# Attention, gated experts, Mamba scan and routed experts over eight batches

A Trainium2 kernel in raw Bass, and a series of changes to it. Each change is traced through the code, then its result is given.

Eight batches pass through two layers. The "A" steps of batch `b + 1` (attention, first expert layer, Mamba projections) are dealt between the "F" steps of batch `b` (state scan, routed experts, output), so each compute engine runs `body("A", -1, 1)`, seven `body("AF", b, par)` calls and `body("F", NB - 1, 1)`. Tensors that cross from A to F, such as `bc3`, `delta`, `du` and `xn1T`, have two halves chosen by `par`, while matmul results go through two shared PSUM banks `work` and the PSUM tensors `facc`, `yacc`, `Bps` and `Cps`. The engines are ordered by hand-written semaphores whose targets in the bodies grow linearly with `b`; `filled` and `emptied` name a step's place in `JOBS` or `IN_BANK`. `Link` orders instructions within one engine and raises a fixed count per body, topped up by `end()`.

## The inputs

The reference program's inputs, by name, type and shape:

~~~text
L0_attn_x: float32 [8, 512, 128]
L0_attn_Wq: float32 [128, 128]
L0_attn_bq: float32 [128]
L0_attn_Wk: float32 [128, 128]
L0_attn_bk: float32 [128]
L0_attn_Wv: float32 [128, 128]
L0_attn_bv: float32 [128]
L0_ffn_gate: float32 [128, 8]
L0_ffn_W1: float32 [8, 128, 256]
L0_ffn_b1: float32 [8, 256]
L0_ffn_W2: float32 [8, 256, 128]
L0_ffn_b2: float32 [8, 128]
L1_attn_norm_w: float32 [128]
L1_attn_in_proj_w: float32 [512, 128]
L1_attn_conv_w: float32 [256, 4]
L1_attn_conv_b: float32 [256]
L1_attn_x_proj_w: float32 [40, 256]
L1_attn_dt_proj_w: float32 [256, 8]
L1_attn_dt_proj_b: float32 [256]
L1_attn_A_log: float32 [256, 16]
L1_attn_D: float32 [256]
L1_attn_out_proj_w: float32 [128, 256]
L1_ffn_centroids: float32 [8, 128]
L1_ffn_gamma: float32 [8, 128]
L1_ffn_beta: float32 [8, 128]
L1_ffn_W1: float32 [8, 512, 128]
L1_ffn_b1: float32 [8, 512]
L1_ffn_W2: float32 [8, 128, 512]
L1_ffn_b2: float32 [8, 128]
~~~

## The kernel

This version passes the check below. Parts that the changes do not touch are left out, as marked.

~~~python
from contextlib import ExitStack
import numpy as np
import concourse.bass as bass
from concourse import mybir
F32 = mybir.dt.float32
BF16 = mybir.dt.bfloat16
ALU = mybir.AluOpType
ACT = mybir.ActivationFunctionType
AX = mybir.AxisListType
NB, T, D = 8, 512, 128
NT = T // 128
E = 8
H0, H1 = 256, 512
NCH = {"A": E * H0 // 128, "F": E * H1 // 128}
DI, NS, TAPS, RANK = 256, 16, 4, 8
NH = DI // 128
STEPS = NS * NH
EPS = 1e-5
LAG = 3
BANKS = 2
def chunk_steps(group):
    per = NCH[group] // E
    out = []
    for c in range(NCH[group] + LAG):
        if c < NCH[group]:
            if c % per == 0:
                out.append(("gb", c // per))
            out.append(("h", c))
        if c >= LAG:
            out.append(("m", c - LAG))
    return out
A_STEPS = ([("ln0", 0), ("xT", 0), ("gl", 0), ("q", 0), ("k", 0), ("v", 0)] + [("s", i) for i in range(NT)]
# ... lines 33 to 35 left out
F_STEPS = ([("sc", 0), ("oh", 0), ("b2", 0)] + chunk_steps("F") + [("fe", 0), ("ft", 0), ("silu", 0)])
NO_BANK = {"ln0", "gate", "b2", "m", "silu", "ln1", "fe"}
COST = {"h": 9, "m": 9, "gb": 3, "q": 9, "k": 9, "v": 9, "s": 9, "o": 9, "xi": 9, "z": 9, "bc": 18, "dt": 18,
        "dl": 9, "b2": 9}
def cost(step):
    return COST.get(step[0], 3)
def merged():
    out = []
    for g, steps in (("F", F_STEPS), ("A", A_STEPS)):
        total, at = sum(cost(s) for s in steps), 0
        for s in steps:
            out.append((at / total, g, s))
            at += cost(s)
    out.sort(key=lambda x: x[0])
    return [(g, s) for _, g, s in out]
ORDER = merged()
def slots(groups):
    run = [(g, s) for g, s in ORDER if g in groups]
    total, at = sum(cost(s) for _, s in run), 0
    out = [[] for _ in range(STEPS)]
    for g, s in run:
        out[min(STEPS - 1, at * STEPS // total)].append((g, s))
        at += cost(s)
    return out
JOBS = {g: [s for gg, s in ORDER if gg == g and s[0] not in NO_BANK] for g in "AF"}
JOBS["C"] = [("op", 0)]
BANK = {}
# ... lines 63 to 66 left out
IN_BANK = {g: [[s for s in JOBS[g] if BANK[g, s] == k] for k in range(BANKS)] for g in "AFC"}
LINKS = {("dve", "A"): 60, ("dve", "F"): 10, ("pool", "A"): 24, ("pool", "F"): 4, ("pool", "C"): 4,
         ("act", "A"): 12, ("act", "F"): 4}
CONSTS = {
    "ident": np.eye(128, dtype=np.float32),
    "rowsel": np.tile(np.eye(32, dtype=np.float32), (3, 1)),
    "first": np.tile(np.arange(E, 0, -1, dtype=np.float32), (128, NT, 1)).reshape(128, NT * E),
}
def build(nc, ins, out):
    nc.disable_value_cache = True
    ctx = ExitStack()
    with ctx:
        def sb(name, shape, dt=F32):
            return ctx.enter_context(nc.sbuf_tensor(name, shape, dt))
        def sem(name):
            return ctx.enter_context(nc.semaphore(name))
        W = {}
# ... lines 84 to 93 left out
        b1f = sb("b1f", [128, NCH["F"]])
        ident = W["ident"]
        x_tok = sb("x_tok", [128, 2, NT, D])
        stats = sb("stats", [128, NT, 6])
        mv = sb("mv", [128, NT, 2])
        ve = sb("ve", [128, NT])
        rstd = sb("rstd", [128, NT])
        xnT = sb("xnT", [128, T])
        qkv = sb("qkv", [128, 5, T])
        qT, kT = qkv[:, 0], qkv[:, 1]
        v_tok, xn_tok, s_tok = (qkv[:, k].rearrange("p (i d) -> p i d", i=NT) for k in (2, 3, 4))
        hT = qkv[:, 1]
        ab, rl = qkv[:, 0:NH], qkv[:, NH:2 * NH]
        nmax = sb("nmax", [128, NT])
        rsum = sb("rsum", [128, NT])
        rs = sb("rs", [128, NT])
        prob = sb("prob", [128, NT, T])
        se = prob[:, 0]
        tmp, ht_tok = (prob[:, k].rearrange("p (i d) -> p i d", i=NT) for k in (1, 2))
        rest = prob[0:96, 3]
        cv, ec = prob[:, 0:NH], prob[:, NH:2 * NH]
        probT = sb("probT", [128, NT, T])
        g0T = probT[:, 0]
        zr, ez = probT[:, 0:NH], probT[:, NH:2 * NH]
        gm = sb("gm", [128, NT])
        gr = sb("gr", [128, NT])
# ... lines 120 to 147 left out
        ohB = sb("ohB", [E, T], BF16)
        fT = sb("fT", [128, T])
        r1 = fT[:].rearrange("p (i d) -> p i d", i=NT)
        g1 = sb("g1", [128, NT, D])
        dA = sb("dA", [128, 4, T])
        st = sb("st", [128, 4, T])
        Cs = sb("Cs", [128, 2, T])
        ot = sb("ot", [128, NT, D])
        work = [ctx.enter_context(nc.psum_tensor(f"work{k}", [128, T], F32)) for k in range(BANKS)]
        facc = {g: ctx.enter_context(nc.psum_tensor("facc" + g, [128, T], F32)) for g in "AF"}
        yacc = [ctx.enter_context(nc.psum_tensor(f"yacc{h}", [128, T], F32)) for h in range(NH)]
        Bps = ctx.enter_context(nc.psum_tensor("Bps", [128, T], F32))
        Cps = ctx.enter_context(nc.psum_tensor("Cps", [128, T], F32))
        loads = {k: sem("load_" + k) for k in ("small", "ffn0", "mamba", "ffn1")}
        ready = {g: sem("ready" + g) for g in "AFC"}
        free = {g: [sem(f"free{g}{k}") for k in range(BANKS)] for g in "AFC"}
        chain = {k: sem("chain_%s_%s" % k) for k in LINKS}
        prep_act, prep_pe, prep_dve = sem("prep_act"), sem("prep_pe"), sem("prep_dve")
        sig = {n: sem(n) for n in (
            "x_in", "stats", "mean0", "rstd0", "xn0", "smax", "g_in", "g_exp", "g_rep", "g_hi", "g_split", "hot",
            "siluA_e", "g0T", "t_sg", "x1", "mean1", "rstd1", "xn1", "ht",
            "cv", "ec", "ec2", "u", "ez2", "zg", "bc_hi", "bc3", "sp", "du",
            "gatedA", "usedA", "accA", "gatedF", "usedF", "fT",
            "a_exp", "alpha", "r1", "siluF_e", "siluF_r", "g1",
            "B_in", "C_in", "C_out", "dA", "dBu", "scan", "P", "y_add", "y_done",
            "yo", "yg", "s1", "ot", "out")}
        def filled(eng, g, step, b):
            eng.wait_ge(ready[g], b * len(JOBS[g]) + JOBS[g].index(step) + 1)
        def emptied(eng, g, step, b):
            k = BANK[g, step]
            eng.wait_ge(free[g][k], b * len(IN_BANK[g][k]) + IN_BANK[g][k].index(step) + 1)
        def bank_free(eng, g, step, b, groups):
            k = BANK[g, step]
            run = [(gg, s) for gg, s in ORDER if gg in groups and BANK.get((gg, s)) == k]
            at = run.index((g, step))
            if at:
                gg, s = run[at - 1]
# ... lines 185 to 190 left out
        def bank(g, step):
            return work[BANK[g, step]]
        def tiles(ap):
            return ap.rearrange("p (i d) -> p i d", i=NT)
        class Link:
            def __init__(self, eng, who, g, b):
                self.eng, self.key, self.b, self.n = eng, (who, g), b, 0
            def __call__(self, ins):
                self.n += 1
                assert self.n <= LINKS[self.key], self.key
                ins.then_inc(chain[self.key], 1)
                self.eng.wait_ge(chain[self.key], self.b * LINKS[self.key] + self.n)
            def end(self):
                if self.n < LINKS[self.key]:
                    self.eng.sem_inc(chain[self.key], LINKS[self.key] - self.n)
        block = ctx.enter_context(nc.Block())
        LOADS = {"small": ["ident", "rowsel", "first", "wqT", "wkT", "wvT", "bq", "bk", "bv", "gate"],
# ... lines 208 to 212 left out
        def _(sp):
            sp.dma_start(x_tok[:, 0], ins["x"][0][0].rearrange("(i p) d -> p i d", p=128)).then_inc(sig["x_in"], 16)
            for part, names in LOADS.items():
                for name in names:
                    sp.dma_start(W[name][:], ins[name][0]).then_inc(loads[part], 16)
            def load(b, par):
                if not isinstance(b, int) or b >= 2:
                    sp.wait_ge(sig["ot"], b - 1)
                sp.dma_start(x_tok[:, par], ins["x"][0][b].rearrange("(i p) d -> p i d", p=128)
                             ).then_inc(sig["x_in"], 16)
            def store(b):
                sp.wait_ge(sig["ot"], b + 1)
                sp.dma_start(out[b].rearrange("(i p) d -> p i d", p=128), ot[:]).then_inc(sig["out"], 16)
            load(1, 1)
            store(0)
            load(2, 0)
            with sp.Fori(0, (NB - 4) // 2) as it:
                for par in (1, 0):
                    store(it * 2 + 2 - par)
                    load(it * 2 + 4 - par, par)
            for b in range(NB - 3, NB):
                store(b)
                if b + 2 < NB:
                    load(b + 2, b % 2)
            sp.wait_ge(sig["out"], 16 * NB)
        @block.tensor
        def _(pe):
            mm = nc.tensor.matmul
            pe.wait_ge(loads["small"], 16 * len(LOADS["small"]))
            pe.wait_ge(prep_dve, 1)
            def a_step(step, b, par, groups):
                g = "A"
                name, i = step
                if name not in NO_BANK:
                    bank_free(pe, g, step, b, groups)
                    w = bank(g, step)
# ... lines 249 to 319 left out
                if last is not None and name not in NO_BANK:
                    last.then_inc(ready[g], 1)
            def expert_step(g, step, b):
                name, i = step
                x = xnT[:] if g == "A" else xn1T[:, f_par[0]]
                w1, w2, b2 = (W[n + g.lower()] for n in ("w1", "w2", "b2"))
                gates = gTf if g == "A" else ohF
                if name == "b2":
                    if g == "A":
                        emptied(pe, g, ("gT", 0), b)
                    else:
                        emptied(pe, g, ("oh", 0), b)
                    pe.wait_ge(sig["accA" if g == "A" else "fT"], b)
                    return mm(facc[g][:], b2[:], gates[:], start=True, stop=False)
                if name == "gb":
                    if g == "A":
                        if i == 0:
                            pe.wait_ge(sig["g_split"], b + 1)
                        return mm(bank(g, step)[:], sel[:, i], g3[:], start=True, stop=True)
                    return mm(bank(g, step)[:], sel[0:E, i], ohB[:], start=True, stop=True)
                if name == "h":
                    return mm(bank(g, step)[:], w1[:, i * 128:(i + 1) * 128], x, start=True, stop=True)
                if name == "m":
                    pe.wait_ge(sig["gated" + g], b * NCH[g] + i + 1)
                    return mm(facc[g][:], w2[:, i * 128:(i + 1) * 128], hid[g][:, i % 4],
                              start=False, stop=(i == NCH[g] - 1)).then_inc(sig["used" + g], 1)
            f_par = [0]
            def f_step(step, b, par, groups):
                g = "F"
                name, i = step
                f_par[0] = par
                if name not in NO_BANK:
                    bank_free(pe, g, step, b, groups)
                    w = bank(g, step)
                if name == "sc":
                    emptied(pe, "A", ("x1T", 0), b)
                    for t in range(NT):
                        last = mm(w[:, t * E:(t + 1) * E], xn1T[:, par, t * 128:(t + 1) * 128], W["centT"][:],
                                  start=True, stop=True)
                elif name == "oh":
                    pe.wait_ge(sig["hot"], b + 1)
                    for t in range(NT):
                        last = nc.tensor.transpose(w[0:E, t * 128:(t + 1) * 128], ohr[:, t], ident[:])
                elif name == "ft":
                    pe.wait_ge(sig["fT"], b + 1)
                    for t in range(NT):
                        last = nc.tensor.transpose(w[:, t * 128:(t + 1) * 128], fT[:, t * 128:(t + 1) * 128], ident[:])
                else:
                    last = expert_step("F", step, b)
                if name not in NO_BANK:
                    last.then_inc(ready[g], 1)
            def spread(n, b, par):
                if n == 0:
                    pe.wait_ge(sig["bc3"], b + 1)
                pe.wait_ge(sig["dBu"], b * STEPS + NH * n)
                mm(Bps[:], sel[:, n], bc3[:, par], start=True, stop=True).then_inc(sig["B_in"], 1)
                pe.wait_ge(sig["C_out"], b * NS + n)
                mm(Cps[:], sel[:, NS + n], bc3[:, par], start=True, stop=True).then_inc(sig["C_in"], 1)
            def add_state(s, b):
                n, h = divmod(s, NH)
                if n == 0:
                    pe.wait_ge(sig["y_done"], b * NH)
                pe.wait_ge(sig["P"], b * STEPS + s + 1)
                mm(yacc[h][:], ident[:], st[:, s % 4], start=(n == 0), stop=(n == NS - 1)).then_inc(sig["y_add"], 1)
            def body(groups, b, par):
                if "F" in groups:
                    spread(0, b, par)
                    deal = slots(groups)
                    for s in range(STEPS):
                        if s % NH == 1 and s // NH + 1 < NS:
                            spread(s // NH + 1, b, par)
                        if s >= 3:
                            add_state(s - 3, b)
                        for g, step in deal[s]:
                            if g == "A":
                                a_step(step, b + 1, 1 - par, groups)
                            else:
                                f_step(step, b, par, groups)
                    for s in range(STEPS - 3, STEPS):
                        add_state(s, b)
                    k = BANK["C", ("op", 0)]
                    if "A" in groups:
                        pe.wait_ge(free["A"][k], (b + 2) * len(IN_BANK["A"][k]))
                    pe.wait_ge(free["F"][k], (b + 1) * len(IN_BANK["F"][k]))
                    pe.wait_ge(sig["yg"], b + 1)
                    for t in range(NT):
                        for h in range(NH):
                            last = mm(work[k][:, t * 128:(t + 1) * 128], du[:, par, h, t * 128:(t + 1) * 128],
                                      W["woutT"][:, h * 128:(h + 1) * 128], start=(h == 0), stop=(h == NH - 1))
                    last.then_inc(ready["C"], 1)
                else:
                    for g, step in ORDER:
                        if g == "A":
                            a_step(step, 0, 0, groups)
            pe.wait_ge(loads["ffn1"], 16 * len(LOADS["ffn1"]))
            for c in range(NCH["F"]):
                last = mm(work[0][:, c:c + 1], W["w1f"][:, c * 128:(c + 1) * 128],
                          W["betaT"][:, c // (H1 // 128):c // (H1 // 128) + 1], start=True, stop=True)
            last.then_inc(prep_pe, 1)
            pe.wait_ge(loads["ffn0"], 16 * len(LOADS["ffn0"]))
            pe.wait_ge(loads["mamba"], 16 * len(LOADS["mamba"]))
            pe.wait_ge(prep_dve, 2)
            body("A", -1, 1)
            body("AF", 0, 0)
            with pe.Fori(0, (NB - 2) // 2) as it:
                body("AF", it * 2 + 1, 1)
                body("AF", it * 2 + 2, 0)
            body("F", NB - 1, 1)
        @block.scalar
        def _(act):
            def go(out, in_, func, **k):
                return nc.scalar.activation(out, in_, func, **k)
            def expert_step(g, step, b):
                name, i = step
                per = NCH[g] // E
                if name == "gb":
                    filled(act, g, step, b)
                    act.wait_ge(sig["gated" + g], b * NCH[g] + (i - 1) * per if i >= 2 else b * NCH[g])
                    go(gbs[g][:, i % 2], bank(g, step)[:], ACT.Copy).then_inc(free[g][BANK[g, step]], 1)
                elif name == "h":
                    filled(act, g, step, b)
                    act.wait_ge(sig["used" + g], b * NCH[g] + i - 3 if i >= 4 else b * NCH[g])
                    bias = W["b1a"] if g == "A" else b1f
                    go(hid[g][:, i % 4], bank(g, step)[:], ACT.Relu, bias=bias[:, i:i + 1]
                       ).then_inc(free[g][BANK[g, step]], 1)
            def split_head(g, step, b, dst, signal):
                filled(act, g, step, b)
                go(dst, bank(g, step)[0:96], ACT.Copy).then_inc(sig[signal], 1)
            def a_step(step, b, par):
# ... lines 449 to 454 left out
                elif name == "xT":
                    filled(act, g, step, b)
                    act.wait_ge(sig["usedA"], b * NCH["A"])
                    go(xnT[:], w[:], ACT.Copy).then_inc(fr, 1)
                elif name == "gl":
                    act.wait_ge(sig["g_in"], b + 1)
                    go(gp[:], gt[:], ACT.Exp).then_inc(sig["g_exp"], 1)
                elif name == "q":
                    filled(act, g, step, b)
                    go(qT, w[:], ACT.Identity, bias=bqs[:], scale=1.0 / D).then_inc(fr, 1)
                elif name == "k":
                    filled(act, g, step, b)
                    go(kT, w[:], ACT.Identity, bias=W["bk"][:]).then_inc(fr, 1)
                elif name == "s":
                    act.wait_ge(sig["smax"], b * NT + i + 1)
                    go(prob[:, i], w[:], ACT.Exp, bias=nmax[:, i:i + 1], accum_out=rsum[:, i:i + 1]).then_inc(fr, 1)
                elif name == "p":
                    filled(act, g, step, b)
                    go(probT[:, i], w[:], ACT.Copy).then_inc(fr, 1)
                elif name == "gT":
                    filled(act, g, step, b)
                    go(gTf[:], w[0:E], ACT.Copy)
                    go(g3[:], w[0:96], ACT.Copy).then_inc(sig["g_hi"], 1)
                elif name == "silu":
                    act.wait_ge(sig["usedA"], (b + 1) * NCH["A"])
                    go(se, facc[g][:], ACT.Exp, scale=-1.0).then_inc(sig["siluA_e"], 1)
                elif name == "x1T":
                    filled(act, g, step, b)
                    go(xn1T[:, par], w[:], ACT.Copy).then_inc(fr, 1)
                elif name == "hT":
                    filled(act, g, step, b)
                    go(hT, w[:], ACT.Copy).then_inc(fr, 1)
                elif name == "xi":
                    filled(act, g, step, b)
                    go(xpad[:, i, TAPS - 1:], w[:], ACT.Copy).then_inc(fr, 1)
                elif name == "z":
                    filled(act, g, step, b)
                    go(zr[:, i], w[:], ACT.Copy)
                    go(ez[:, i], w[:], ACT.Exp, scale=-1.0).then_inc(fr, 1)
                    act.wait_ge(sig["cv"], b * NH + i + 1)
                    go(ec[:, i], cv[:, i], ACT.Exp, scale=-1.0).then_inc(sig["ec"], 1)
                elif name == "bc":
                    split_head(g, step, b, bc3[:, par], "bc_hi")
                elif name == "dt":
                    filled(act, g, step, b)
                    go(dt8[:], w[0:RANK], ACT.Copy).then_inc(fr, 1)
                elif name == "dl":
                    filled(act, g, step, b)
                    go(rl[:, i], w[:], ACT.Relu, bias=W["dtb"][:, i:i + 1])
                    lk[g](go(ab[:, i], w[:], ACT.Abs, bias=W["dtb"][:, i:i + 1]))
                    lk[g](go(ab[:, i], ab[:, i], ACT.Exp, scale=-1.0))
                    go(cv[:, i], ab[:, i], ACT.Ln, bias=1.0).then_inc(fr, 1)
            lk = {}
            def f_step(step, b, par):
                g = "F"
                name, i = step
                w = bank(g, step) if name not in NO_BANK else None
                if name in ("gb", "h"):
                    expert_step(g, step, b)
                elif name == "sc":
                    act.wait_ge(sig["hot"], b + 1)
                    go(alpha[:], am[:], ACT.Exp, scale=-1.0).then_inc(sig["a_exp"], 1)
                elif name == "oh":
                    filled(act, g, step, b)
                    go(ohF[:], w[0:E], ACT.Copy)
                    go(ohB[:], w[0:E], ACT.Copy).then_inc(free[g][BANK[g, step]], 1)
                elif name == "fe":
                    act.wait_ge(sig["usedF"], (b + 1) * NCH["F"])
                    go(fT[:], facc[g][:], ACT.Copy).then_inc(sig["fT"], 1)
                elif name == "silu":
                    act.wait_ge(sig["r1"], b + 1)
                    go(g1[:], r1, ACT.Exp, scale=-1.0).then_inc(sig["siluF_e"], 1)
            def copy_c(n, b):
                act.wait_ge(sig["C_in"], b * NS + n + 1)
                act.wait_ge(sig["P"], b * STEPS + NH * (n - 1) if n >= 2 else b * STEPS)
                go(Cs[:, n % 2], Cps[:], ACT.Copy).then_inc(sig["C_out"], 1)
            def decay(s, b, par):
                n, h = divmod(s, NH)
                if s == 0:
                    act.wait_ge(sig["du"], NH * (b + 1))
                act.wait_ge(sig["scan"], b * STEPS + s - 3 if s >= 4 else b * STEPS)
                go(dA[:, s % 4], delta[:, par, h], ACT.Exp, scale=Aneg[:, h * NS + n:h * NS + n + 1]
                   ).then_inc(sig["dA"], 1)
            def body(groups, b, par):
                lk["A"] = Link(act, "act", "A", b + 1)
                if "F" in groups:
                    copy_c(0, b)
                    decay(0, b, par)
                    deal = slots(groups)
                    for s in range(STEPS):
                        if s % NH == 1 and s // NH + 1 < NS:
                            copy_c(s // NH + 1, b)
                        if s + 1 < STEPS:
                            decay(s + 1, b, par)
                        for g, step in deal[s]:
                            if g == "A":
                                a_step(step, b + 1, 1 - par)
                            else:
                                f_step(step, b, par)
                else:
                    for g, step in ORDER:
                        if g == "A":
                            a_step(step, 0, 0)
                if "A" in groups:
                    lk["A"].end()
            act.wait_ge(loads["small"], 16 * len(LOADS["small"]))
            act.wait_ge(loads["ffn0"], 16 * len(LOADS["ffn0"]))
            act.wait_ge(loads["mamba"], 16 * len(LOADS["mamba"]))
            act.wait_ge(loads["ffn1"], 16 * len(LOADS["ffn1"]))
            go(bqs[:], W["bq"][:], ACT.Copy, scale=1.0 / D)
            go(Aneg[:], W["alog"][:], ACT.Exp).then_inc(prep_act, 1)
            act.wait_ge(prep_dve, 3)
            body("A", -1, 1)
            body("AF", 0, 0)
            with act.Fori(0, (NB - 2) // 2) as it:
                body("AF", it * 2 + 1, 1)
                body("AF", it * 2 + 2, 0)
            body("F", NB - 1, 1)
        @block.vector
        def _(dve):
            V = nc.vector
            lk = {}
            def spread8(ap):
                return ap.unsqueeze(2).broadcast_to([128, NT, E])
            def moments(g, x, signal):
                for t in range(NT):
                    last = V.bn_stats(stats[:, t], x[:, t])
                lk[g](last)
                dve.sem_inc(sig["stats"], 1)
                for t in range(NT):
                    last = V.bn_aggr(mv[:, t], stats[:, t])
                last.then_inc(sig[signal], 1)
            def first_max(g, p, m, e, hot):
                lk[g](V.tensor_reduce(m[:], p[:], AX.X, ALU.max))
                lk[g](V.tensor_tensor(e[:], p[:], spread8(m[:]), ALU.is_equal))
                lk[g](V.tensor_tensor(e[:], e[:], tiles8(W["first"]), ALU.mult))
                lk[g](V.tensor_reduce(fm[:] if g == "F" else gr[:], e[:], AX.X, ALU.max))
                lk[g](V.tensor_tensor(hot[:], e[:], spread8(fm[:] if g == "F" else gr[:]), ALU.is_equal))
            def tiles8(t):
                return t[:].rearrange("p (i e) -> p i e", e=E)
            def split_rest(g, step, b, dst, head, signal):
                w = bank(g, step)
                dve.wait_ge(sig[head], b + 1)
                k = V.tensor_tensor(rest, w[0:96], dst, ALU.subtract)
                k.then_inc(free[g][BANK[g, step]], 1)
                emptied(dve, g, step, b)
                V.tensor_copy(dst[32:64], rest[32:64])
                lk[g](V.tensor_copy(midp[64:96], rest[64:96]))
                V.tensor_tensor(dst[64:96], rest[64:96], midp[64:96], ALU.subtract).then_inc(sig[signal], 1)
            def a_step(step, b, par):
                g = "A"
# ... lines 606 to 616 left out
                elif name == "v":
                    filled(dve, g, step, b)
                    V.tensor_tensor(v_tok, tiles(w[:]), W["bv"][:].unsqueeze(1).broadcast_to([128, NT, D]), ALU.add
                                    ).then_inc(fr, 1)
                elif name == "s":
                    filled(dve, g, step, b)
                    V.tensor_reduce(nmax[:, i:i + 1], w[:], AX.X, ALU.max, negate=True).then_inc(sig["smax"], 1)
                elif name == "gl":
                    filled(dve, g, step, b)
                    wl = w[:, 0:NT * E].rearrange("p (i e) -> p i e", e=E)
                    lk[g](V.tensor_reduce(gm[:], wl, AX.X, ALU.max))
                    V.tensor_tensor(gt[:], wl, spread8(gm[:]), ALU.subtract).then_inc(sig["g_in"], 1)
                    dve.wait_ge(sig["g_in"], b + 1)
                    dve.sem_inc(fr, 1)
# ... lines 631 to 649 left out
                elif name == "o":
                    filled(dve, g, step, b)
                    lk[g](V.reciprocal(rs[:], rsum[:]))
                    V.tensor_tensor(s_tok, tiles(w[:]), rs[:].unsqueeze(2).broadcast_to([128, NT, D]), ALU.mult
                                    ).then_inc(fr, 1)
                elif name == "h":
                    emptied(dve, g, step, b)
                    emptied(dve, g, ("gb", i // (NCH[g] // E)), b)
                    V.tensor_tensor(hid[g][:, i % 4], hid[g][:, i % 4], gbs[g][:, i // (NCH[g] // E) % 2], ALU.mult
                                    ).then_inc(sig["gatedA"], 1)
                elif name == "silu":
                    dve.wait_ge(sig["siluA_e"], b + 1)
# ... lines 662 to 666 left out
                elif name == "ft":
                    filled(dve, g, step, b)
                    V.tensor_tensor(tmp, tiles(w[:]), s_tok, ALU.mult).then_inc(fr, 1)
                elif name == "ln1":
                    dve.wait_ge(sig["x1"], b + 1)
# ... lines 672 to 681 left out
                elif name == "xi":
# ... lines 683 to 686 left out
                    for k in range(1, TAPS):
# ... lines 688 to 690 left out
                        if k < TAPS - 1:
                            lk[g](last)
                    last.then_inc(sig["cv"], 1)
                elif name == "z":
                    dve.wait_ge(sig["ec"], b * NH + i + 1)
                    lk[g](V.tensor_scalar(ec[:, i], ec[:, i], 1.0, None, ALU.add))
                    V.reciprocal(ec[:, i], ec[:, i]).then_inc(sig["ec2"], 1)
                    emptied(dve, g, step, b)
                    lk[g](V.tensor_scalar(ez[:, i], ez[:, i], 1.0, None, ALU.add))
                    V.reciprocal(ez[:, i], ez[:, i]).then_inc(sig["ez2"], 1)
                elif name == "bc":
                    split_rest(g, step, b, bc3[:, par], "bc_hi", "bc3")
            def f_step(step, b, par):
                g = "F"
                name, i = step
                w = bank(g, step) if name not in NO_BANK else None
                if name == "sc":
                    filled(dve, g, step, b)
                    wl = w[:, 0:NT * E].rearrange("p (i e) -> p i e", e=E)
                    first_max(g, wl, am, feq, ohr)
                    dve.sem_inc(sig["hot"], 1)
                    dve.sem_inc(free[g][BANK[g, step]], 1)
                    dve.wait_ge(sig["a_exp"], b + 1)
                    lk[g](V.tensor_scalar(alpha[:], alpha[:], 1.0, None, ALU.add))
                    V.reciprocal(alpha[:], alpha[:]).then_inc(sig["alpha"], 1)
                elif name == "ft":
                    filled(dve, g, step, b)
                    dve.wait_ge(sig["alpha"], b + 1)
                    for t in range(NT):
                        last = V.scalar_tensor_tensor(r1[:, t], w[:, t * 128:(t + 1) * 128], alpha[:, t:t + 1],
                                                      xn1_tok[:, par, t], ALU.mult, ALU.add)
                    last.then_inc(sig["r1"], 1)
                    dve.wait_ge(sig["r1"], b + 1)
                    dve.sem_inc(free[g][BANK[g, step]], 1)
                elif name == "silu":
                    dve.wait_ge(sig["siluF_e"], b + 1)
                    lk[g](V.tensor_scalar(g1[:], g1[:], 1.0, None, ALU.add))
                    V.reciprocal(g1[:], g1[:]).then_inc(sig["siluF_r"], 1)
            def scan_input(s, b, par):
                n, h = divmod(s, NH)
                if s == 0:
                    dve.wait_ge(sig["du"], NH * (b + 1))
                if h == 0:
                    dve.wait_ge(sig["B_in"], b * NS + n + 1)
                dve.wait_ge(sig["y_add"], b * STEPS + s - 3 if s >= 4 else b * STEPS)
                V.tensor_tensor(st[:, s % 4], Bps[:], du[:, par, h], ALU.mult).then_inc(sig["dBu"], 1)
            def scan(s, b):
                dve.wait_ge(sig["dA"], b * STEPS + s + 1)
                dve.wait_ge(sig["dBu"], b * STEPS + s + 1)
                V.tensor_tensor_scan(st[:, s % 4], dA[:, s % 4], st[:, s % 4], 0.0, ALU.mult, ALU.add
                                     ).then_inc(sig["scan"], 1)
            def body(groups, b, par):
                lk["A"], lk["F"] = Link(dve, "dve", "A", b + 1), Link(dve, "dve", "F", b)
                if "F" in groups:
                    scan_input(0, b, par)
                    deal = slots(groups)
                    for s in range(STEPS):
                        if s + 1 < STEPS:
                            scan_input(s + 1, b, par)
                        scan(s, b)
                        for g, step in deal[s]:
                            if g == "A":
                                a_step(step, b + 1, 1 - par)
                            else:
                                f_step(step, b, par)
                    dve.wait_ge(sig["y_add"], (b + 1) * STEPS)
                    dve.wait_ge(ready["C"], b)
                    for h in range(NH):
                        V.scalar_tensor_tensor(du[:, par, h], u[:, par, h], W["dskip"][:, h:h + 1], yacc[h][:],
                                               ALU.mult, ALU.add).then_inc(sig["y_done"], 1)
                    dve.wait_ge(ready["C"], b + 1)
                    dve.wait_ge(sig["out"], 16 * b)
                    V.tensor_tensor(ot[:], tiles(work[BANK["C", ("op", 0)]][:]), xn1_tok[:, par], ALU.add
                                    ).then_inc(free["C"][BANK["C", ("op", 0)]], 1)
                else:
                    for g, step in ORDER:
                        if g == "A":
                            a_step(step, 0, 0)
                if "A" in groups:
                    lk["A"].end()
                if "F" in groups:
                    lk["F"].end()
# ... lines 773 to 780 left out
            dve.wait_ge(loads["mamba"], 16 * len(LOADS["mamba"]))
            V.tensor_scalar(W["winT"][:], W["winT"][:], W["norm_w"][:], None, ALU.mult)
            dve.wait_ge(loads["ffn1"], 16 * len(LOADS["ffn1"]))
            dve.wait_ge(prep_pe, 1)
            V.tensor_tensor(b1f[:], work[0][:, 0:NCH["F"]], W["b1f_raw"][:], ALU.add)
            for e in range(E):
                last = V.tensor_scalar(W["w1f"][:, e * H1:(e + 1) * H1], W["w1f"][:, e * H1:(e + 1) * H1],
                                       W["gammaT"][:, e:e + 1], None, ALU.mult)
            last.then_inc(prep_dve, 1)
            dve.wait_ge(prep_act, 1)
            V.tensor_scalar(Aneg[:], Aneg[:], -1.0, None, ALU.mult).then_inc(prep_dve, 1)
            body("A", -1, 1)
            body("AF", 0, 0)
            with dve.Fori(0, (NB - 2) // 2) as it:
                body("AF", it * 2 + 1, 1)
                body("AF", it * 2 + 2, 0)
            body("F", NB - 1, 1)
        @block.gpsimd
        def _(pool):
            G = nc.gpsimd
            lk = {}
            def a_step(step, b, par):
                g = "A"
                name, i = step
                if name in ("ln0", "ln1"):
                    k = name[2]
                    pool.wait_ge(sig["mean" + k], b + 1)
                    lk[g](G.tensor_tensor(ve[:], mv[:, :, 1], eps[:], ALU.add))
                    last = G.tensor_tensor(rstd[:], ve[:], neghalf[:], ALU.pow)
                    if name == "ln0":
                        last.then_inc(sig["rstd0"], 1)
                    else:
                        lk[g](last)
                        lk[g](G.tensor_tensor(q2[:], rstd[:], rstd[:], ALU.mult))
                        lk[g](G.tensor_tensor(q2[:], q2[:], mv[:, :, 1], ALU.mult))
                        lk[g](G.tensor_tensor(q2[:], q2[:], eps[:], ALU.add))
                        G.tensor_tensor(rstd2[:], q2[:], neghalf[:], ALU.pow).then_inc(sig["rstd1"], 1)
                elif name == "ft":
                    emptied(pool, g, step, b)
                    G.tensor_tensor(x_tok[:, par], x_tok[:, par], tmp, ALU.add).then_inc(sig["x1"], 1)
                elif name == "z":
                    pool.wait_ge(sig["ec2"], b * NH + i + 1)
                    G.tensor_tensor(u[:, par, i], cv[:, i], ec[:, i], ALU.mult).then_inc(sig["u"], 1)
                    pool.wait_ge(sig["ez2"], b * NH + i + 1)
                    G.tensor_tensor(zg[:, par, i], zr[:, i], ez[:, i], ALU.mult).then_inc(sig["zg"], 1)
                elif name == "dl":
                    emptied(pool, g, step, b)
                    d = delta[:, par, i]
                    G.tensor_tensor(d, rl[:, i], cv[:, i], ALU.add)
                    lk[g](G.tensor_scalar(ez[:, i], ab[:, i], 1.0, -1.0, ALU.add, ALU.add))
                    lk[g](G.tensor_tensor(ez[:, i], ab[:, i], ez[:, i], ALU.subtract))
                    lk[g](G.tensor_tensor(d, d, ez[:, i], ALU.add))
                    G.tensor_tensor(du[:, par, i], d, u[:, par, i], ALU.mult).then_inc(sig["du"], 1)
            def f_step(step, b, par):
                g = "F"
                name, i = step
                if name == "h":
                    emptied(pool, g, step, b)
                    emptied(pool, g, ("gb", i // (NCH[g] // E)), b)
                    G.tensor_tensor(hid[g][:, i % 4], hid[g][:, i % 4], gbs[g][:, i // (NCH[g] // E) % 2], ALU.mult
                                    ).then_inc(sig["gatedF"], 1)
                elif name == "silu":
                    pool.wait_ge(sig["siluF_r"], b + 1)
                    G.tensor_tensor(g1[:], g1[:], r1, ALU.mult).then_inc(sig["g1"], 1)
            def times_c(s, b):
                n, h = divmod(s, NH)
                if h == 0:
                    pool.wait_ge(sig["C_out"], b * NS + n + 1)
                pool.wait_ge(sig["scan"], b * STEPS + s + 1)
                G.tensor_tensor(st[:, s % 4], st[:, s % 4], Cs[:, n % 2], ALU.mult).then_inc(sig["P"], 1)
            def body(groups, b, par):
                lk["A"], lk["C"] = Link(pool, "pool", "A", b + 1), Link(pool, "pool", "C", b)
                if "F" in groups:
                    deal = slots(groups)
                    for s in range(STEPS):
                        times_c(s, b)
                        for g, step in deal[s]:
                            if g == "A":
                                a_step(step, b + 1, 1 - par)
                            else:
                                f_step(step, b, par)
                    pool.wait_ge(sig["y_done"], NH * (b + 1))
                    pool.wait_ge(sig["zg"], NH * (b + 1))
                    G.tensor_tensor(du[:, par], du[:, par], zg[:, par], ALU.mult).then_inc(sig["yg"], 1)
                    pool.wait_ge(sig["g1"], b + 1)
                    pool.wait_ge(free["C"][BANK["C", ("op", 0)]], b + 1)
                    lk["C"](G.tensor_tensor(ot[:], ot[:], g1[:], ALU.mult))
                    G.tensor_tensor(ot[:], ot[:], x_tok[:, par], ALU.add).then_inc(sig["ot"], 1)
                else:
                    for g, step in ORDER:
                        if g == "A":
                            a_step(step, 0, 0)
                if "A" in groups:
                    lk["A"].end()
                if "F" in groups:
                    lk["C"].end()
            body("A", -1, 1)
            body("AF", 0, 0)
            with pool.Fori(0, (NB - 2) // 2) as it:
                body("AF", it * 2 + 1, 1)
                body("AF", it * 2 + 2, 0)
            body("F", NB - 1, 1)
def layouts(i):
    def halves(a):
        return a.reshape(NH, 128, -1).transpose(1, 0, 2).reshape(128, -1)
    xp = i["L1_attn_x_proj_w"]
    bcrows = xp[RANK:]
    bc3 = np.concatenate([bcrows] * 3, 0).T
    col = lambda a: a.reshape(-1, 128).T
    return {
        "x": i["L0_attn_x"],
        **CONSTS,
        "wqT": i["L0_attn_Wq"].T, "wkT": i["L0_attn_Wk"].T, "wvT": i["L0_attn_Wv"].T,
        "bq": col(i["L0_attn_bq"]), "bk": col(i["L0_attn_bk"]),
        "bv": np.broadcast_to(i["L0_attn_bv"], (128, D)),
        "gate": i["L0_ffn_gate"],
        "w1a": i["L0_ffn_W1"].transpose(1, 0, 2).reshape(D, -1),
        "b1a": col(i["L0_ffn_b1"]),
        "w2a": i["L0_ffn_W2"].reshape(-1, 128, D).transpose(1, 0, 2).reshape(128, -1),
        "b2a": i["L0_ffn_b2"],
        "norm_w": col(i["L1_attn_norm_w"]),
        "winT": i["L1_attn_in_proj_w"].T,
        "conv_w": halves(i["L1_attn_conv_w"]), "conv_b": col(i["L1_attn_conv_b"]),
        "xpBC": halves(bc3), "xpDT": halves(xp[:RANK].T),
        "dtpT": i["L1_attn_dt_proj_w"].T, "dtb": col(i["L1_attn_dt_proj_b"]),
        "alog": halves(i["L1_attn_A_log"]), "dskip": col(i["L1_attn_D"]),
        "woutT": halves(i["L1_attn_out_proj_w"].T),
        "centT": i["L1_ffn_centroids"].T, "gammaT": i["L1_ffn_gamma"].T, "betaT": i["L1_ffn_beta"].T,
        "w1f": i["L1_ffn_W1"].transpose(2, 0, 1).reshape(D, -1),
        "b1f_raw": col(i["L1_ffn_b1"]),
        "w2f": i["L1_ffn_W2"].reshape(E, D, H1 // 128, 128).transpose(3, 0, 2, 1).reshape(128, -1),
        "b2f": i["L1_ffn_b2"],
    }
def kernel(**inputs):
# ... lines 915 to 918 left out
    for name, a in layouts({k: np.asarray(v) for k, v in inputs.items()}).items():
        a = np.ascontiguousarray(a)
        arrays[f"in_{name}_dram"] = a
        t = nc.dram_tensor(f"in_{name}_dram", a.shape, mybir.dt.from_np(a.dtype), kind="ExternalInput")
        ins[name] = (t.ap(), list(a.shape))
    out = nc.dram_tensor("out_dram", (NB, T, D), F32, kind="ExternalOutput").ap()
# ... lines 925 to 928 left out
~~~

## The check

Each version is built for the chip and then run in the instruction-level simulator with its race detector on. The run must end, and the outputs must be finite and agree with the reference within bounds. A version can fail by a data race (a PSUM bank conflict among them), a semaphore race, a deadlock, NaN or inf, wrong values, a read of memory that it has not written, or a refusal by the build. The simulator fills memory that was never written with NaN and refuses most reads of bytes that still belong to an earlier tile.

## Change 1, to the kernel above

~~~diff
--- before.py
+++ after.py
@@ -103,7 +103,7 @@
         qT, kT = qkv[:, 0], qkv[:, 1]
         v_tok, xn_tok, s_tok = (qkv[:, k].rearrange("p (i d) -> p i d", i=NT) for k in (2, 3, 4))
         hT = qkv[:, 1]
-        ab, rl = qkv[:, 0:NH], qkv[:, NH:2 * NH]
+        ab, rl, lg = qkv[:, 0:NH], qkv[:, NH:2 * NH], qkv[:, 4]
         nmax = sb("nmax", [128, NT])
         rsum = sb("rsum", [128, NT])
         rs = sb("rs", [128, NT])
@@ -167,9 +167,9 @@
             "x_in", "stats", "mean0", "rstd0", "xn0", "smax", "g_in", "g_exp", "g_rep", "g_hi", "g_split", "hot",
             "siluA_e", "g0T", "t_sg", "x1", "mean1", "rstd1", "xn1", "ht",
             "cv", "ec", "ec2", "u", "ez2", "zg", "bc_hi", "bc3", "sp", "du",
-            "gatedA", "usedA", "accA", "gatedF", "usedF", "fT",
+            "gatedA", "usedA", "accA", "gatedF", "usedF", "accF", "fT",
             "a_exp", "alpha", "r1", "siluF_e", "siluF_r", "g1",
-            "B_in", "C_in", "C_out", "dA", "dBu", "scan", "P", "y_add", "y_done",
+            "B_in", "B_used", "C_in", "C_out", "dA", "dBu", "scan", "P", "y_add", "y_done",
             "yo", "yg", "s1", "ot", "out")}
         def filled(eng, g, step, b):
             eng.wait_ge(ready[g], b * len(JOBS[g]) + JOBS[g].index(step) + 1)
@@ -224,16 +224,12 @@
                 sp.wait_ge(sig["ot"], b + 1)
                 sp.dma_start(out[b].rearrange("(i p) d -> p i d", p=128), ot[:]).then_inc(sig["out"], 16)
             load(1, 1)
-            store(0)
-            load(2, 0)
-            with sp.Fori(0, (NB - 4) // 2) as it:
-                for par in (1, 0):
-                    store(it * 2 + 2 - par)
-                    load(it * 2 + 4 - par, par)
-            for b in range(NB - 3, NB):
-                store(b)
-                if b + 2 < NB:
-                    load(b + 2, b % 2)
+            with sp.Fori(0, (NB - 2) // 2) as it:
+                for par in range(2):
+                    store(it * 2 + par)
+                    load(it * 2 + par + 2, par)
+            store(NB - 2)
+            store(NB - 1)
             sp.wait_ge(sig["out"], 16 * NB)
         @block.tensor
         def _(pe):
@@ -329,7 +325,7 @@
                         emptied(pe, g, ("gT", 0), b)
                     else:
                         emptied(pe, g, ("oh", 0), b)
-                    pe.wait_ge(sig["accA" if g == "A" else "fT"], b)
+                    pe.wait_ge(sig["acc" + g], b)
                     return mm(facc[g][:], b2[:], gates[:], start=True, stop=False)
                 if name == "gb":
                     if g == "A":
@@ -371,7 +367,7 @@
             def spread(n, b, par):
                 if n == 0:
                     pe.wait_ge(sig["bc3"], b + 1)
-                pe.wait_ge(sig["dBu"], b * STEPS + NH * n)
+                pe.wait_ge(sig["B_used"], b * STEPS + NH * n)
                 mm(Bps[:], sel[:, n], bc3[:, par], start=True, stop=True).then_inc(sig["B_in"], 1)
                 pe.wait_ge(sig["C_out"], b * NS + n)
                 mm(Cps[:], sel[:, NS + n], bc3[:, par], start=True, stop=True).then_inc(sig["C_in"], 1)
@@ -420,10 +416,10 @@
             pe.wait_ge(loads["mamba"], 16 * len(LOADS["mamba"]))
             pe.wait_ge(prep_dve, 2)
             body("A", -1, 1)
-            body("AF", 0, 0)
             with pe.Fori(0, (NB - 2) // 2) as it:
+                body("AF", it * 2, 0)
                 body("AF", it * 2 + 1, 1)
-                body("AF", it * 2 + 2, 0)
+            body("AF", NB - 2, 0)
             body("F", NB - 1, 1)
         @block.scalar
         def _(act):
@@ -503,7 +499,7 @@
                     go(rl[:, i], w[:], ACT.Relu, bias=W["dtb"][:, i:i + 1])
                     lk[g](go(ab[:, i], w[:], ACT.Abs, bias=W["dtb"][:, i:i + 1]))
                     lk[g](go(ab[:, i], ab[:, i], ACT.Exp, scale=-1.0))
-                    go(cv[:, i], ab[:, i], ACT.Ln, bias=1.0).then_inc(fr, 1)
+                    go(lg, ab[:, i], ACT.Ln, bias=1.0).then_inc(fr, 1)
             lk = {}
             def f_step(step, b, par):
                 g = "F"
@@ -565,10 +561,10 @@
             go(Aneg[:], W["alog"][:], ACT.Exp).then_inc(prep_act, 1)
             act.wait_ge(prep_dve, 3)
             body("A", -1, 1)
-            body("AF", 0, 0)
             with act.Fori(0, (NB - 2) // 2) as it:
+                body("AF", it * 2, 0)
                 body("AF", it * 2 + 1, 1)
-                body("AF", it * 2 + 2, 0)
+            body("AF", NB - 2, 0)
             body("F", NB - 1, 1)
         @block.vector
         def _(dve):
@@ -790,10 +786,10 @@
             dve.wait_ge(prep_act, 1)
             V.tensor_scalar(Aneg[:], Aneg[:], -1.0, None, ALU.mult).then_inc(prep_dve, 1)
             body("A", -1, 1)
-            body("AF", 0, 0)
             with dve.Fori(0, (NB - 2) // 2) as it:
+                body("AF", it * 2, 0)
                 body("AF", it * 2 + 1, 1)
-                body("AF", it * 2 + 2, 0)
+            body("AF", NB - 2, 0)
             body("F", NB - 1, 1)
         @block.gpsimd
         def _(pool):
@@ -826,10 +822,10 @@
                 elif name == "dl":
                     emptied(pool, g, step, b)
                     d = delta[:, par, i]
-                    G.tensor_tensor(d, rl[:, i], cv[:, i], ALU.add)
-                    lk[g](G.tensor_scalar(ez[:, i], ab[:, i], 1.0, -1.0, ALU.add, ALU.add))
-                    lk[g](G.tensor_tensor(ez[:, i], ab[:, i], ez[:, i], ALU.subtract))
-                    lk[g](G.tensor_tensor(d, d, ez[:, i], ALU.add))
+                    G.tensor_tensor(d, rl[:, i], lg, ALU.add)
+                    lk[g](G.tensor_scalar(ec[:, i], ab[:, i], 1.0, -1.0, ALU.add, ALU.add))
+                    lk[g](G.tensor_tensor(ec[:, i], ab[:, i], ec[:, i], ALU.subtract))
+                    lk[g](G.tensor_tensor(d, d, ec[:, i], ALU.add))
                     G.tensor_tensor(du[:, par, i], d, u[:, par, i], ALU.mult).then_inc(sig["du"], 1)
             def f_step(step, b, par):
                 g = "F"
@@ -875,10 +871,10 @@
                 if "F" in groups:
                     lk["C"].end()
             body("A", -1, 1)
-            body("AF", 0, 0)
             with pool.Fori(0, (NB - 2) // 2) as it:
+                body("AF", it * 2, 0)
                 body("AF", it * 2 + 1, 1)
-                body("AF", it * 2 + 2, 0)
+            body("AF", NB - 2, 0)
             body("F", NB - 1, 1)
 def layouts(i):
     def halves(a):
~~~

The change re-rolls the batch loops on all engines, makes `spread` and `expert_step` wait on new semaphores `B_used` and `accF`, and moves the `dl` scratch to `lg` and `ec`. Two things are to be checked: whether `B_used` and `accF` are raised to every count waited for, and whether `lg`, shared by both halves, is read by Pool before the Scalar engine's next `Ln` overwrites it.

`B_used` is waited for in `spread` and `accF` in the F `b2` step, through `sig["acc" + g]`. The starting kernel's `sig` has neither key, so no unchanged line can raise them, and the diff adds no increment. Both stay 0, while `spread(1, 0, 0)` asks for 2 and `b2` of batch 1 asks for 1. The tensor engine would park in batch 0.

`body("A", -1, 1)` comes earlier and needs neither, since it runs only A steps. In it `lg` is the single block `qkv[:, 4]`. The `Ln` of `dl` 0 writes it and raises `fr`; Pool passes `emptied` and reads it in `G.tensor_tensor(d, rl[:, i], lg, ALU.add)`, which raises nothing. Pool's signal to others from `dl` is `du`, awaited in `decay` and `scan_input`, both F code.

For `dl` 1 the scalar engine waits for `filled`, raised by the tensor engine, and for its own links, and `Ln` writes `lg` again. That write to `qkv` is not ordered behind Pool's read: a data race, met in `body("A", -1, 1)`.

Verdict: it fails with a data race.

Result: the version failed with a data race.

~~~text
RaceCondition: Single-core race (core 0)
WRITE(qkv) without proper synchronization with prior op READ(qkv) which is Pool instruction #19, but this WRITE is only synchronized with Pool instructions through #17.
Prior Instruction I-15481 :  PL TensorTensor wait:S[freeA0]>=18 out=[dt.float32@delta_set:[[2048, 128], [1, 512]]] in=[dt.float32@qkv_set+1024:[[2560, 128], [1, 512]], dt.float32@qkv_set+2048:[[2560, 128], [1, 512]]] op=AluOpType.add 
Current Instruction I-5878 : ACT Activation wait:S[chain_act_A]>=4 out=[dt.float32@qkv_set+2048:[[2560, 128], [1, 512]]] in=[dt.float32@qkv_set+512:[[2560, 128], [1, 512]], 1, 1, 0] func=ActivationFunctionType.Ln  update:S[freeA1]++1
~~~

## Change 2, to the kernel above

~~~diff
--- before.py
+++ after.py
@@ -420,10 +420,10 @@
             pe.wait_ge(loads["mamba"], 16 * len(LOADS["mamba"]))
             pe.wait_ge(prep_dve, 2)
             body("A", -1, 1)
-            body("AF", 0, 0)
             with pe.Fori(0, (NB - 2) // 2) as it:
+                body("AF", it * 2, 0)
                 body("AF", it * 2 + 1, 1)
-                body("AF", it * 2 + 2, 0)
+            body("AF", NB - 2, 0)
             body("F", NB - 1, 1)
         @block.scalar
         def _(act):
@@ -790,10 +790,10 @@
             dve.wait_ge(prep_act, 1)
             V.tensor_scalar(Aneg[:], Aneg[:], -1.0, None, ALU.mult).then_inc(prep_dve, 1)
             body("A", -1, 1)
-            body("AF", 0, 0)
             with dve.Fori(0, (NB - 2) // 2) as it:
+                body("AF", it * 2, 0)
                 body("AF", it * 2 + 1, 1)
-                body("AF", it * 2 + 2, 0)
+            body("AF", NB - 2, 0)
             body("F", NB - 1, 1)
         @block.gpsimd
         def _(pool):
@@ -875,10 +875,10 @@
                 if "F" in groups:
                     lk["C"].end()
             body("A", -1, 1)
-            body("AF", 0, 0)
             with pool.Fori(0, (NB - 2) // 2) as it:
+                body("AF", it * 2, 0)
                 body("AF", it * 2 + 1, 1)
-                body("AF", it * 2 + 2, 0)
+            body("AF", NB - 2, 0)
             body("F", NB - 1, 1)
 def layouts(i):
     def halves(a):
~~~

The change moves the peeled `body("AF", ...)` call from before the `Fori` to after it on the tensor, vector and Pool engines, leaving the scalar and sync engines as they were. Two things are to be checked: whether every engine still runs the same batches in the same order with the same `par`, and whether waits computed from `b` hold when the loop's first `b` is 0.

The tensor, vector and Pool engines now run three trips of `body("AF", it * 2, 0)` and `body("AF", it * 2 + 1, 1)`, which are batches 0 to 5, then (6, 0) and (7, 1). The scalar engine runs (0, 0), three trips covering (1, 1) to (6, 0), then (7, 1). The sequences are equal, and `par` is `b` modulo 2 in each. The Trainium skill ("Trainium Architecture — The Big Picture") gives every engine its own instruction stream, synchronized only through semaphores, so trip boundaries need not coincide.

With `b` = 0, `spread` asks for `dBu` and `C_out` at `n * 2` and `n`, `add_state` for `y_done` at 0, and the vector engine for `ready["C"]` at 0 and then 1, and `out` at 0. `spread` also needs `bc3` at 1 and `scan_input` needs `du` at 2; `body("A", -1, 1)` raises both. Its `end()` leaves the A links at 60 on the vector engine and 24 on Pool, exactly where `Link(..., b + 1)` starts. These targets are linear in `b`, so the loop value gives the same numbers as the literal 0.

Verdict: it passes the check.

Result: the version passed the check.

## Change 3, on top of change 2

~~~diff
--- before.py
+++ after.py
@@ -224,16 +224,12 @@
                 sp.wait_ge(sig["ot"], b + 1)
                 sp.dma_start(out[b].rearrange("(i p) d -> p i d", p=128), ot[:]).then_inc(sig["out"], 16)
             load(1, 1)
-            store(0)
-            load(2, 0)
-            with sp.Fori(0, (NB - 4) // 2) as it:
-                for par in (1, 0):
-                    store(it * 2 + 2 - par)
-                    load(it * 2 + 4 - par, par)
-            for b in range(NB - 3, NB):
-                store(b)
-                if b + 2 < NB:
-                    load(b + 2, b % 2)
+            with sp.Fori(0, (NB - 2) // 2) as it:
+                for par in range(2):
+                    store(it * 2 + par)
+                    load(it * 2 + par + 2, par)
+            store(NB - 2)
+            store(NB - 1)
             sp.wait_ge(sig["out"], 16 * NB)
         @block.tensor
         def _(pe):
@@ -565,10 +561,10 @@
             go(Aneg[:], W["alog"][:], ACT.Exp).then_inc(prep_act, 1)
             act.wait_ge(prep_dve, 3)
             body("A", -1, 1)
-            body("AF", 0, 0)
             with act.Fori(0, (NB - 2) // 2) as it:
+                body("AF", it * 2, 0)
                 body("AF", it * 2 + 1, 1)
-                body("AF", it * 2 + 2, 0)
+            body("AF", NB - 2, 0)
             body("F", NB - 1, 1)
         @block.vector
         def _(dve):
~~~

The change folds the sync engine's peeled stores and loads into one `Fori` and moves the scalar engine's peeled `body("AF", ...)` call behind its loop. Two things are to be checked: whether the sync engine issues each `store` and `load` once, in an order that respects `ot` and the halves of `x_tok`, and whether the scalar engine's semaphore targets are right for a loop starting at batch 0.

`x_tok[:, 0]` is filled at the start and `load(1, 1)` follows. Three trips over `par` 0 and 1 issue `store` 0 to 5 and `load` 2 to 7, and the tail issues `store` 6 and 7. Each transfer is issued once, and `out` reaches 128, which is `16 * NB`. In the loop `b` is not an int, so `load` waits for `ot` at `b - 1`, the count that the `store` just before it also awaits. Pool raises that count with the addition that reads `x_tok[:, par]` for batch `b - 2`, so the half is free. The vector engine rewrites `ot` only after `out` reaches `16 * b`.

The scalar engine now visits 0 to 5 in its loop, then (6, 0) and (7, 1), the same order with the same halves. At `b` = 0, `copy_c` asks for `C_in` at `n + 1`; `decay` asks for `du` at 2, raised by Pool's two `dl` steps in `body("A", -1, 1)`, and for `scan` at 0 or `s - 3`. `Link` starts at 12, where the first `end()` left it.

Verdict: it passes the check.

Result: the version passed the check.

## Change 4, to the kernel above

~~~diff
--- before.py
+++ after.py
@@ -875,10 +875,10 @@
                 if "F" in groups:
                     lk["C"].end()
             body("A", -1, 1)
-            body("AF", 0, 0)
             with pool.Fori(0, (NB - 2) // 2) as it:
+                body("AF", it * 2, 0)
                 body("AF", it * 2 + 1, 1)
-                body("AF", it * 2 + 2, 0)
+            body("AF", NB - 2, 0)
             body("F", NB - 1, 1)
 def layouts(i):
     def halves(a):
~~~

The change moves the Pool engine's peeled `body("AF", ...)` call from before its `Fori` to after it, while the other engines keep their loops. Two things are to be checked: whether Pool visits the same sequence of `b` and `par` as the engines it exchanges semaphores with, and whether the `Link` targets on `chain` and the waits in `times_c` hold for a loop starting at batch 0.

Pool now runs `body("A", -1, 1)`, three trips with `it * 2` and `it * 2 + 1`, then (6, 0) and (7, 1). The other compute engines run (0, 0), three trips covering 1 to 6, then (7, 1). Both orders are 0 to 7 with `par` equal to `b` modulo 2, so each Pool signal (`P`, `du`, `yg`, `ot`) is raised as often and in the same order as its waiters count it. The waits name totals, not trips; the sync engine's loop of two trips already runs beside loops of three.

A `Link` counts `n` from 0 within one `body` call, and `end()` tops it up to a constant, 24 for A and 4 for C. The prologue leaves A at 24, which is the start for `b` = 0, since `Link` gets `b + 1`; C starts at 0. Before batch 6 the totals are 7 × 24 = 168 and 6 × 4 = 24, again the starts that `b` = 6 gives. `times_c` asks for `C_out` at `b * 16 + n + 1` and `scan` at `b * 32 + s + 1`: 1 and 1 for its first call, 97 and 193 for batch 6.

Verdict: it passes the check.

Result: the version passed the check.
